# A change to a kernel

A Trainium2 kernel in Tile. Each change is traced through the code before it is run; then its result is given, and at the end why.

## The inputs

From the reference program:

~~~python
kernel_name = 'mk_seq_postln_d1_jaxref_r4_ce2c85'
~~~

The reference program's inputs, by name, type and shape:

~~~text
L0_attn_x: float32 [1, 4096, 256]
L0_attn_W_in: float32 [1024, 256]
L0_attn_W_conv: float32 [512, 1, 4]
L0_attn_b_conv: float32 [512]
L0_attn_W_dt: float32 [512, 512]
L0_attn_b_dt: float32 [512]
L0_attn_W_B: float32 [16, 512]
L0_attn_W_C: float32 [16, 512]
L0_attn_A_log: float32 [512, 16]
L0_attn_W_out: float32 [256, 512]
L0_ffn_router_weight: float32 [32, 256]
L0_ffn_e_score_bias: float32 [32]
L0_ffn_gate_up_proj: float32 [32, 256, 256]
L0_ffn_down_proj: float32 [32, 256, 128]
L0_ffn_shared_gate_w: float32 [256, 256]
L0_ffn_shared_up_w: float32 [256, 256]
L0_ffn_shared_down_w: float32 [256, 256]
~~~

## The kernel

This version passes the check below. Parts that the changes do not touch are left out, as marked.

~~~python
from contextlib import ExitStack
import concourse.bass as bass
import concourse.tile as tile
from concourse import mybir
from concourse.bass import ts
from concourse.masks import make_identity
from concourse._compat import with_exitstack
F32 = mybir.dt.float32
AF = mybir.ActivationFunctionType
ALU = mybir.AluOpType
AX = mybir.AxisListType
PSUM = bass.MemoryType.PSUM
DRAM = bass.MemoryType.DRAM
P = 128
T = 512
NB = T // P
EPS = 1e-5
NORM_MIN = 1e-12
TOP_K = 6
BIG = 1610612736.0
I32 = mybir.dt.int32
PAD = -1.2345678e33
GONE = -3.0e38
# ... lines 24 to 29 left out
def rounds(k):
    for _ in range(k):
        yield
def beside(gens, gap):
    gens, going, wait = list(gens), [], 0
    while gens or going:
        going = [g for g in going if alive(g)]
        if gens and wait <= 0:
            g = gens.pop(0)
            wait = gap
            if alive(g):
                going.append(g)
        wait -= 1
        if gens or going:
            yield
# ... lines 45 to 65 left out
):
    nc = tc.nc
    L, D = x.shape
    KD = D // P
# ... lines 70 to 75 left out
    SIZES = [T] * (L // T)
    NC = len(SIZES)
    AT = [sum(SIZES[:c]) for c in range(NC + 1)]
    E = router_t.shape[1]
    IS = sh_gate_t.shape[1]
    NSH = IS // P
    ID = D
    WT = D + 1
    RW = WT + E
    LANES = 3
    AHEAD = 2
    BANKS = 3
    MORE = 5
    SLOTS = L * TOP_K // P + E - 1
    SLOTS += SLOTS % 2
    DUMMY = float(SLOTS * P)
    QC = -(-SLOTS // P)
    NEW = T * TOP_K // P
    PLACES = [NEW * 2 // 3] + [NEW] * (NC - 2)
    PLACES.append(SLOTS - AT[NC - 1] * TOP_K // P + E)
    PLACES[-1] += -PLACES[-1] % 4
    full = [sum(PLACES[: c + 1]) for c in range(NC)]
    SURE = full[NC - 2] + PLACES[-1] // 2 // 4 * 4
    def blocks(c):
        return SIZES[c] // P
    const = ctx.enter_context(tc.tile_pool(name="const", bufs=1))
    stat = ctx.enter_context(tc.tile_pool(name="stat", bufs=1))
    q1 = ctx.enter_context(tc.tile_pool(name="q1", bufs=1))
    q2 = ctx.enter_context(tc.tile_pool(name="q2", bufs=2))
    dram = ctx.enter_context(tc.tile_pool(name="dram", bufs=2, space=DRAM))
    dr1 = ctx.enter_context(tc.tile_pool(name="dr1", bufs=1, space=DRAM))
    ps_m = ctx.enter_context(tc.tile_pool(name="ps_m", bufs=BANKS, space=PSUM))
# ... lines 108 to 115 stand in the diff
        turn[0] += 1
        return pools[turn[0] % len(pools)].tile([P, T], F32, tag="mm", name=name)
    def free():
        held[0] -= 1
    live = {}
    def take(tag, n):
        while live.get(tag, 0) >= n:
            yield
        live[tag] = live.get(tag, 0) + 1
    def give(tag):
        live[tag] -= 1
# ... lines 127 to 132 stand in the diff
            step()
    ident = const.tile([P, P], F32, tag="ident", name="ident")
    make_identity(nc, ident)
    def normalize(rows, name):
        n = len(rows)
        mv = stat.tile([P, 16, 2], F32, tag="mv", name=f"mv_{name}", bufs=2)[:, :n]
        for b, row in enumerate(rows):
            st = stat.tile([P, 6], F32, tag="bn", name=f"bn_{name}_{b}", bufs=2)
            nc.vector.bn_stats(st, row)
            nc.vector.bn_aggr(mv[:, b, :], st)
        rstd = stat.tile([P, 16], F32, tag="rstd", name=f"rstd_{name}", bufs=2)[:, :n]
# ... lines 144 to 147 left out
        nc.vector.reciprocal(rstd, rstd)
        shift = stat.tile([P, 16], F32, tag="shift", name=f"shift_{name}", bufs=2)[:, :n]
        nc.vector.scalar_tensor_tensor(
            shift, mv[:, :, 0], -1.0, rstd, ALU.mult, ALU.mult
        )
        yield
        for b, row in enumerate(rows):
            nc.scalar.activation(
                row, row, AF.Identity, bias=shift[:, b : b + 1], scale=rstd[:, b : b + 1]
            )
    def load_expert_constants():
        nc.sync.dma_start(rw, router_t.rearrange("(k p) e -> p k e", p=P))
        nc.sync.dma_start(sbias, score_bias.partition_broadcast(P))
        nc.sync.dma_start(sg_w, sh_gate_t.rearrange("(k p) i -> p k i", p=P))
        nc.sync.dma_start(su_w, sh_up_t.rearrange("(k p) i -> p k i", p=P))
        nc.sync.dma_start(sd_w, sh_down_t.rearrange("(k p) d -> p k d", p=P))
        nc.vector.tensor_scalar_mul(sd_w, sd_w, 0.5)
    rw = const.tile([P, KD, E], F32, tag="rw", name="rw")
    sbias = const.tile([P, E], F32, tag="sbias", name="sbias")
    sg_w = const.tile([P, KD, IS], F32, tag="sg_w", name="sg_w")
    su_w = const.tile([P, KD, IS], F32, tag="su_w", name="su_w")
    sd_w = const.tile([P, NSH, D], F32, tag="sd_w", name="sd_w")
# ... lines 170 to 172 left out
    nc.gpsimd.affine_select(
        upto, ones, pattern=[[1, P]], compare_op=ALU.is_ge, fill=0.0,
        base=0, channel_multiplier=-1,
    )
    rows_i = const.tile([P, L // P + 1], I32, tag="rows_i", name="rows_i")
    nc.gpsimd.iota(rows_i, pattern=[[P, L // P + 1]], base=0, channel_multiplier=1)
    place_i = const.tile([P, QC], I32, tag="place_i", name="place_i")
    nc.gpsimd.iota(place_i, pattern=[[P * P, QC]], base=0, channel_multiplier=P)
# ... lines 181 to 186 left out
    rows_f = const.tile([P, L // P + 1], F32, tag="rows_f", name="rows_f")
    nc.vector.tensor_copy(rows_f, rows_i)
    blank = const.tile([P, RW], F32, tag="blank", name="blank")
    nc.vector.memset(blank, 0.0)
    nc.vector.tensor_copy(blank[:, ID : ID + 1], rows_f[:, L // P : L // P + 1])
# ... lines 192 to 201 left out
    xs = dr1.tile([(SLOTS + 1) * P, RW], F32, tag="xs", name="xs")
    acc = [dr1.tile([L + P, D], F32, tag=f"acc{i}", name=f"acc_{i}") for i in range(LANES)]
    def bound(c):
        return AT[c + 1] * TOP_K // P + E - 1 if c < NC - 1 else SLOTS
    cleared_for = []
    def blanked(lo, hi, c):
        for j in range(lo, hi, 4):
            k = min(j + 4, hi)
            i = nc.sync.dma_start(
                xs[j * P : k * P, :].rearrange("(j p) f -> p j f", p=P),
                blank.unsqueeze(1).to_broadcast([P, k - j, RW]),
            )
            for v in puts + reads:
                tc.declare_no_dep(i.ins, v, reason="tiles not begun")
            cleared_for.append((c, i.ins))
            yield
    def cleared():
        for i in range(LANES):
            for lo in range(0 if i else L, L + P, T):
                hi = min(lo + T, L + P)
                nc.sync.dma_start(
                    acc[i][lo:hi, :].rearrange("(j p) f -> p j f", p=P),
                    blank[:, :D].unsqueeze(1).to_broadcast([P, (hi - lo) // P, D]),
# ... lines 225 to 228 left out
    puts, reads, adds = [], [], []
    def prepare(c):
        nb, Tc = blocks(c), SIZES[c]
        row = row_of[c]
        x1T = q1.tile([P, KD, T], F32, tag="x1T", name=f"x1T_{c}")
        prob = stat.tile([P, NB, E], F32, tag="prob", name=f"prob_{c}")[:, :nb]
        mask = stat.tile([P, NB, E], F32, tag="mask", name=f"mask_{c}")[:, :nb]
# ... lines 236 to 351 stand in the diff
        def sm_tile(what, shape=None):
            return stat.tile(shape or [P, E], F32, tag=what, name=f"{what}_{c}")
        before = sm_tile("before", [P, NB, E])[:, :nb]
        nc.vector.tensor_copy(before[:, 0, :], run)
        for b in range(1, nb):
# ... lines 357 to 363 stand in the diff
        nc.tensor.matmul(
            flat, upto, mask.rearrange("p b e -> p (b e)"), start=True, stop=False
        )
        nc.tensor.matmul(
# ... lines 368 to 374 stand in the diff
        nc.vector.tensor_scalar(up, pc, half, BIG, ALU.add, ALU.add)
        nc.vector.tensor_scalar_add(up, up, -BIG)
        if c < NC - 1:
            nc.vector.tensor_scalar(down, pc, -half, BIG, ALU.add, ALU.add)
# ... lines 379 to 383 left out
        nc.vector.tensor_tensor_scan(
            end, ones[:, :E], new, total[:, 0:1], ALU.mult, ALU.add
# ... lines 386 to 389 left out
        nc.vector.scalar_tensor_tensor(
            delta, opened, float(P), start, ALU.add, ALU.subtract
        )
        key = sm_tile("key", [P, NB, E])[:, :nb]
        pk3 = flat.rearrange("p (b e) -> p b e", e=E)
        def wide(t):
            return t.unsqueeze(1).to_broadcast([P, nb, E])
# ... lines 397 to 400 left out
        nc.vector.tensor_mul(key, key, mask)
        free()
        best = sm_tile("best", [P, NB, 8])[:, :nb]
        for b in range(nb):
            nc.vector.max(best[:, b, :], key[:, b, :])
        nc.vector.tensor_scalar_add(at, best, -1.0)
        threads.append(copies(c, at))
# ... lines 408 to 412 left out
        nc.vector.tensor_tensor_scan(
            fend, ones[:, :E], fin, total[:, 1:2], ALU.mult, ALU.add
        )
        nc.vector.tensor_sub(fstart, fend, fin)
        base, first = sm_tile("base_e"), sm_tile("first")
        nc.vector.tensor_sub(base, start, part)
        nc.vector.scalar_tensor_tensor(
            base, base, -DUMMY, fstart, ALU.add, ALU.subtract
        )
        nc.vector.scalar_tensor_tensor(first, part, 0.0, delta, ALU.is_gt, ALU.mult)
# ... lines 423 to 464 left out
        with nc.allow_non_contiguous_dma(reason="two short lists"):
# ... lines 466 to 478 left out
    def copies(c, at):
        row, n = row_of[c], 0
# ... lines 481 to 508 left out
    def behind_puts(ins, c):
# ... lines 510 to 513 left out
        for j in puts:
            if j.name not in puts_of[c]:
                tc.declare_no_dep(ins, j, reason="rows of full tiles")
        for name in puts_of[c]:
            tc.add_manual_dep(
                ins, name,
                mybir.DependencyInfo(mybir.DependencyClass.Sync, mybir.DependencyReason.DATA),
                reason="rows of this chunk",
            )
    def loaded(c, j, weights):
        first = full[c] - PLACES[c]
        if (j - first) % 4 == 0:
            n = min(4, full[c] - j)
            v = [
                nc.values_load_multi_w_load_instructions(
                    order_of[c][w : w + 1, j - first : j - first + n],
                    engines=[mybir.EngineType.SP]
                    + ([mybir.EngineType.PE] if w and weights is None else []),
                    min_val=0, max_val=most,
                    skip_runtime_bounds_check_because="the lists hold rows and experts",
# ... lines 534 to 538 left out
            if weights is not None:
                yield
        xt = q2.tile([P, 2, D + 1], F32, tag="xt", name=f"xt_{j}", bufs=3)
        wt = q2.tile([P, 2], F32, tag="wt", name=f"wt_{j}", bufs=8)
        gu, dn = [], []
        for i in range(2):
            if i and weights is not None:
                yield
            r, e = values[j + i]
            a = nc.sync.dma_start(xt[:, i, :], xs[bass.ds(r, P), : D + 1])
            with nc.allow_non_contiguous_dma(reason="one weight a row"):
                b = nc.sync.dma_start(
                    wt[:, i : i + 1], xs[bass.ds(r, P), bass.ds(e + WT, 1)]
                )
            behind_puts(a.ins, c)
            behind_puts(b.ins, c)
            if weights is None:
                gu.append(e)
                continue
            t = weights.tile([P, KD, 2 * P], F32, tag="gu", name=f"gu_{j + i}", bufs=6)
# ... lines 559 to 561 left out
            gu.append(t)
            t = weights.tile([P, D], F32, tag="dn", name=f"dn_{j + i}", bufs=8)
            nc.sync.dma_start(t, down_t[bass.ds(e, 1), :, :].rearrange("o p d -> p (o d)"))
            dn.append(t)
# ... lines 566 to 578 stand in the diff
        no = q2.tile([P, 2], I32, tag="no", name=f"no_{j}", bufs=8)
        nc.scalar.copy(no, xt[:, :, D])
        turned_out.add(j)
        yield
        return xT, no
    def added(j, po, wt, no, behind):
        tag, n = ("ytl", 4) if behind else ("yt", 2)
        yield from take(tag, n)
        yt = (f3 if behind else q2).tile([P, 2, D], F32, tag=tag, name=f"{tag}_{j}", bufs=n)
        for i in range(2):
            nc.scalar.mul(yt[:, i, :], po[:, i, :], wt[:, i : i + 1])
        free()
        yield
        for i in range(2):
            yield
            apart_from[0] = False
            a = nc.gpsimd.indirect_dma_start(
                out=acc[(j + i) % LANES],
# ... lines 597 to 599 left out
                compute_op=ALU.add,
            )
            adds.append(a.ins)
# ... lines 603 to 609 stand in the diff
                for k in range(KD):
                    nc.tensor.matmul(
                        pg[:, h, i, :], gu[i][:, k, ts(h, P)], xT[:, i, k, :],
# ... lines 613 to 620 stand in the diff
        hm = q2.tile([P, 2, P], F32, tag="hm", name=f"hm_{j}")
        nc.vector.scalar_tensor_tensor(gt, gt, 1.0, pg[:, 0, :, :], ALU.add, ALU.mult)
# ... lines 623 to 635 stand in the diff
        def begin(upto):
            while begun[0] < upto:
                k = begun[0]
                begun[0] += 1
# ... lines 640 to 646 stand in the diff
                yield from begin(i)
                while not stored:
                    yield
            if c not in copied or c not in order_of:
                yield from begin(i)
                while c not in copied or c not in order_of:
                    yield
                if c >= NC - 2:
                    yield from rounds(4)
            if weights is not None:
                yield from take("dn", 4)
            while i > 2 and items[i - 3][1] not in turned_out:
                yield
            st[i] = yield from loaded(c, j, weights)
            yield from begin(i + 1 - AHEAD)
            if i < AHEAD:
                yield from rounds(4)
        yield from begin(len(items))
        while any(g in threads for g in going):
            yield
    def stage(c):
        own = c < NC - 2
        return [(c, j, own) for j in range(full[c - 1] if c else 0, full[c], 2)]
    GU = KD * 2 * P
    fw = ctx.enter_context(tc.tile_pool(name="fw", bufs=1))
    wall = fw.tile([P, E, GU + D], F32, tag="wall", name="wall")
    place_in = wall.rearrange("p e i -> p (e i)")
    used = [0]
    def cut(*shape):
# ... lines 676 to 680 left out
        assert used[0] <= E * (GU + D)
# ... lines 682 to 686 left out
    def experts():
        return used[0] // (GU + D)
    taps = cut(M, TAPS, P)
    w_dt = cut(M, DI)
    scratch = cut(M, T)
    xin = cut(M, H + T)
    odd = (NC - 1) % 2
    us, dts, xTs = [None, None], [None, None], [None, None]
    us[1 - odd], dts[1 - odd], xTs[1 - odd] = cut(M, T), cut(M, T), cut(KD, T)
    bc_all = cut(T)
# ... lines 697 to 706 left out
    def walls():
# ... lines 708 to 712 left out
        for ready, until in zip(free_at, READY):
            while not ready():
                yield
            while e < until:
                nc.sync.dma_start(
                    wall[:, e, :GU].rearrange("p (k i) -> p k i", k=KD),
# ... lines 719 to 723 left out
                if not scanned:
                    yield from rounds(2)
        stored.append(True)
    qw = ctx.enter_context(tc.tile_pool(name="qw", bufs=6))
    with ExitStack() as c1:
# ... lines 729 to 733 left out
        def load_x(c):
            t = scratch.rearrange("p m t -> p (m t)")[:, : blocks(c) * D]
            t = t.rearrange("p (b d) -> p b d", d=D)
            nc.sync.dma_start(
                t, x[AT[c] : AT[c] + SIZES[c], :].rearrange("(b p) d -> p b d", p=P)
# ... lines 739 to 747 left out
        with nc.allow_non_contiguous_dma(reason="two small vectors"):
# ... lines 749 to 764 left out
        def front(c, gap):
            nb, Tc = blocks(c), SIZES[c]
            xT = xTs[c % 2]
            xT_of[c] = xT
# ... lines 769 to 779 stand in the diff
            if c:
                last = SIZES[c - 1]
                nc.gpsimd.tensor_copy(xin[:, :, 0:H], xin[:, :, last : last + H])
            yield
# ... lines 784 to 797 stand in the diff
                if not c:
                    taken = xin[:, m, : H + T]
                    nc.vector.tensor_scalar(
                        u[:, m, :], taken[:, :Tc], wcv[:, m, 0:1], bcv[:, m : m + 1],
                        ALU.mult, ALU.add,
                    )
                    for k in range(1, TAPS):
                        nc.vector.scalar_tensor_tensor(
                            u[:, m, :], taken[:, k : k + Tc], wcv[:, m, k : k + 1],
# ... lines 807 to 820 stand in the diff
            if c:
                yield from gate(c - 1)
            else:
# ... lines 824 to 828 left out
            yield
            nc.scalar.activation(u, u, AF.Silu)
            if c:
# ... lines 832 to 845 stand in the diff
            dt = dts[c % 2][:, :, :Tc]
# ... lines 847 to 860 stand in the diff
                nc.scalar.add(pd, e[:, m, :], 1.0)
                yield
                yield
                nc.vector.scalar_tensor_tensor(
                    pd, pd, -1.0, e[:, m, :], ALU.add, ALU.subtract
                )
                nc.vector.tensor_sub(dt[:, m, :], dt[:, m, :], pd)
                free()
            yield
            bcd = dram.tile([2 * NS, T], F32, tag="bcd", name=f"bcd_{c}")[:, :Tc]
            nc.sync.dma_start(bcd, bc)
            bcd_of[c] = bcd
            yield from beside([stepped(m) for m in range(M)], gap)
            for two in range(0, M, 2):
                yield
                while held[0] > len(pools) - 2:
                    yield
                lns = [bank(f"ln_{c}_{m}")[:, :Tc] for m in (two, two + 1)]
# ... lines 879 to 881 left out
                for m, ln in zip((two, two + 1), lns):
# ... lines 883 to 885 left out
                    nc.scalar.copy(dt[:, m, :], ln)
                    free()
                    stepped_to.add((c, m))
            if c + 1 < NC:
                yield from rounds(4)
                load_x(c + 1)
        def gate(c):
            while c - 1 not in z_done and c:
                yield
# ... lines 895 to 908 stand in the diff
        def last_gate():
            yield from gate(NC - 1)
            yield
            nc.scalar.activation(z_of[NC - 1], z_of[NC - 1], AF.Silu)
            gated.add(NC - 1)
        def load_rows(c):
            yield from rounds(3)
            while c and c - 1 not in copied:
                yield
            yield from rounds(1)
            row_of[c] = q1.tile([P, NB, RW], F32, tag="row", name=f"row_{c}")
            nc.sync.dma_start(
                row_of[c][:, : blocks(c), :D],
                x[AT[c] : AT[c] + SIZES[c], :].rearrange("(b p) d -> p b d", p=P),
            )
            rows_in.add(c)
        def tail(c):
            nb = blocks(c)
            threads.append(load_rows(c))
            while (c, G - 1) not in multiplied:
# ... lines 929 to 939 stand in the diff
                gts[b] = gt
            for h in range(nb // 2):
                gts = {}
                while c not in rows_in:
# ... lines 944 to 950 stand in the diff
                        nc.tensor.matmul(
                            po[:, b, :], gts[2 * h + b][:, ts(k, P)], w_out[:, k, :],
                            start=(k == 0), stop=(k == M - 1),
# ... lines 954 to 960 stand in the diff
            yield from normalize([row_of[c][:, b, :D] for b in range(nb)], f"a{c}")
            yield
            yield from prepare(c)
        def short(c):
            return SIZES[c] < T
        units = [
            (c, g, s, i) for c in range(NC) for g in range(G)
# ... lines 968 to 972 left out
        def load_bc(k, which):
            if k >= len(units) // 2:
                return
            c, g, s, _ = units[2 * k]
            t = p3.tile(
                [P, T], F32, tag="bc"[which] + "b", name=f"{'bc'[which]}b_{c}_{g}_{s}",
                bufs=3 + which,
            )
            if short(c):
                rows = bcd_of[c].rearrange("(s i w) t -> s w i t", i=2, w=2)[s, which]
                nc.sync.dma_start(
                    t.rearrange("p (i t) -> p i t", i=2), rows.partition_broadcast(P)
# ... lines 985 to 990 left out
        def row_for(q, which):
            c, g, s, i = units[q]
            t = (c_of if which else b_of)[q // 2]
            if short(c):
                t = t[:, ts(i, SIZES[c])]
                return t.unsqueeze(1).to_broadcast([P, 2, SIZES[c]])
# ... lines 997 to 999 left out
        def du_at(q):
# ... lines 1001 to 1004 left out
            du = p3.tile([P, T], F32, tag="du", name=f"du_{q}", bufs=6)
# ... lines 1006 to 1042 left out
        def summed(q):
# ... lines 1044 to 1048 left out
            if opens:
                y_of[c, g] = [
                    ps_y.tile([P, 2, DI // G], F32, tag=f"y{h}", name=f"y_{c}_{g}_{h}")
# ... lines 1052 to 1054 left out
            for j in range(k):
                for b in range(nb):
                    nc.tensor.matmul(
                        y_of[c, g][b // 2][:, b % 2, ts(m + j - 2 * g, P)],
                        hc[:, ts(j * nb + b, P)], ident,
# ... lines 1060 to 1063 left out
        def multiply(c, g):
            assert c in gated
            for h, y in enumerate(y_of.pop((c, g))):
                part = z_of[c][:, 2 * h : 2 * h + 2, ts(g, DI // G)]
                nc.vector.tensor_mul(part, y, part)
            multiplied.add((c, g))
        pt = bank("warm")
        for _ in range(8):
            for b in range(NB):
                nc.tensor.transpose(pt[:, ts(b, P)], ident, ident)
        free()
        first = front(0, 1)
# ... lines 1076 to 1079 left out
        threads.append(first)
        early = False
        while (0, G - 1) not in stepped_to:
# ... lines 1083 to 1085 left out
            elif not early:
                early = True
                nc.scalar.activation(aneg, aneg, AF.Exp)
# ... lines 1089 to 1094 left out
        load_bc(3, 0)
        exp_at(0)
        exp_at(1)
# ... lines 1098 to 1103 stand in the diff
            if g == 0 and s == 0 and i == 0:
                mains = []
                if c == 0:
                    mains += [blanks, first]
                    threads.remove(first)
                else:
                    mains.append(tail(c - 1))
# ... lines 1111 to 1117 stand in the diff
                    threads.append(last_tail)
                if 0 < c:
                    ahead = blanked(bound(c - 1), bound(c), c)
                if c == 2:
                    items = [item for c in range(NC) for item in stage(c)]
                    rest = tiles([item for item in items if item[1] < SURE])
# ... lines 1124 to 1130 stand in the diff
                load_bc(q // 2 + 3, 1)
            if q:
                keep(q - 1)
# ... lines 1134 to 1137 left out
            h = h_of.pop(q) if c + 1 == NC else h_of[q]
            n, m, k = state(q)
            nc.vector.tensor_tensor_scan(
                h, h, du_of.pop(q), hlast[:, n, m : m + 1], ALU.mult, ALU.add
# ... lines 1142 to 1145 left out
            hc = p3.tile([P, T], F32, tag="hc", name=f"hc_{q}", bufs=6)
            nc.vector.tensor_mul(parts(q, hc), parts(q, h), row_for(q, 1))
            hc_of[q] = hc
            if q and s == 0 and i == 0:
                while pending:
                    summed(pending.pop(0))
                over = units[q - 1][:2]
            pending.append(q)
            if q > 1 and s == 0 and i == 1:
                multiply(*over)
            while pending and pending[0] <= q - 3:
                summed(pending.pop(0))
            step()
            if left[c] == 6:
                drain(*mains[c > 0 :])
            if left[c] == 0 and 0 < c:
                assert not alive(ahead)
        while pending:
            summed(pending.pop(0))
# ... lines 1165 to 1175 stand in the diff
                w = wall[:, bass.ds(es[i], 1), ts(k, 2 * P)].rearrange("p o i -> p (o i)")
                nc.tensor.matmul(
                    pg[:, i].rearrange("p h t -> p (h t)"), xT[:, i, k, :], w,
# ... lines 1179 to 1185 stand in the diff
        nc.vector.scalar_tensor_tensor(gt, gt, 1.0, pg[:, :, 0, :], ALU.add, ALU.mult)
# ... lines 1187 to 1207 stand in the diff
    def rows_of(t, b, n):
        return t[b * P : (b + n) * P, :].rearrange("(p b) d -> p b d", p=P)
    def finish(b):
        part = wall[:, b : b + MANY, :].rearrange("p e i -> p (e i)")
        part = part.rearrange("p (l b d) -> p l b d", l=LANES, d=D)
        for i in range(LANES):
            nc.sync.dma_start(part[:, i], rows_of(acc[i], b, MANY))
# ... lines 1215 to 1222 left out
    while threads:
        step()
    beyond = nc.values_load_multi_w_load_instructions(
        order_of[NC - 1][0:1, SURE - full[NC - 2] : SURE - full[NC - 2] + 1], min_val=0, max_val=SLOTS * P,
        skip_runtime_bounds_check_because="the lists hold rows",
    )[1][0]
    with tc.If(beyond < SLOTS * P):
        threads.append(tiles([item for item in items if item[1] >= SURE]))
        while threads:
            step()
    most = L // P
    threads.append(beside([finish(b) for b in range(0, most, MANY)], 1))
    while threads:
        step()
def kernel(**inputs):
# ... lines 1238 to 1242 left out
    a = {k: np.asarray(v) for k, v in inputs.items()}
# ... lines 1244 to 1246 left out
    ins = {
        "x": x.reshape(-1, x.shape[-1]),
        "w_in_t": a["L0_attn_W_in"].T,
        "w_conv": a["L0_attn_W_conv"][:, 0, :],
        "b_conv": a["L0_attn_b_conv"],
        "w_dt_t": a["L0_attn_W_dt"].T,
        "b_dt": a["L0_attn_b_dt"],
        "w_bc_t": w_bc.T,
        "a_log": a["L0_attn_A_log"],
        "w_out_t": a["L0_attn_W_out"].T,
        "router_t": a["L0_ffn_router_weight"].T,
# ... lines 1258 to 1284 left out
~~~

## The check

Each version is built for the chip and then run in the instruction-level simulator with its race detector on. The run must end, and the outputs must be finite and agree with the reference within bounds. A version can fail by a data race, a semaphore race, a deadlock, NaN or inf, wrong values, a read of memory that it has not written, or a refusal by the build. The simulator fills memory that was never written with NaN and refuses most reads of bytes that still belong to an earlier tile. Tile gives a tile its slot at its first write; tiles of one tag take their slots in the order in which the code first writes them, while other ready work may be reordered; a deadlock over slots is found when the kernel is built.

## Change 1, to the kernel above

~~~diff
--- before.py
+++ after.py
@@ -108,8 +108,21 @@
     ctx.enter_context(tc.manual_schedule())
     held, turn = [0], [0]
     pools = [ps_m] * BANKS
-    def room():
-        while held[0] >= len(pools):
+    PACE, LITTLE = 2.3, 1.6
+    out_at, done_at, paced = [0.0], [0.0], [False]
+    def room(work):
+        def full_up():
+            left = out_at[0] - done_at[0]
+            return held[0] >= len(pools) or (
+                paced[0] and left > LITTLE and left + work > PACE
+            )
+        while full_up():
+            yield
+        out_at[0] += work
+    def made(at=None):
+        at = out_at[0] if at is None else at
+        yield
+        while paced[0] and done_at[0] < at - 0.01:
             yield
     def bank(name):
         held[0] += 1
@@ -127,6 +140,7 @@
     threads = []
     apart_from = [False]
     def step():
+        done_at[0] = min(out_at[0], done_at[0] + PACE)
         threads[:] = [g for g in threads if alive(g)]
     def drain(*gens):
         while any(g in threads for g in gens):
@@ -236,116 +250,123 @@
         hms = []
         x1T_of[c], hms_of[c] = x1T, hms
         def turned(k):
-            yield from room()
+            yield from room(0.8)
             pt = bank(f"pt_{c}_{k}")
             for b in range(nb):
                 nc.tensor.transpose(pt[:, ts(b, P)], row[:, b, ts(k, P)], ident)
-            yield
+            yield from made()
             nc.scalar.copy(x1T[:, k, :Tc], pt[:, :Tc])
             free()
         yield from beside([turned(k) for k in range(KD)], 1)
-        nc.scalar.copy(
-            row[:, :nb, ID : ID + 1],
-            rows_f[:, AT[c] // P : AT[c] // P + nb].unsqueeze(2),
-        )
-        yield
-        yield from room()
-        pr = bank(f"pr_{c}")
-        lg = pr[:, : nb * E].rearrange("p (b e) -> p b e", e=E)
-        for b in range(nb):
-            for k in range(KD):
-                nc.tensor.matmul(
-                    lg[:, b, :], x1T[:, k, ts(b, P)], rw[:, k, :],
-                    start=(k == 0), stop=(k == KD - 1),
-                )
-        yield
-        yield
-        mx = stat.tile([P, NB], F32, tag="mx", name=f"mx_{c}")[:, :nb]
-        nc.vector.tensor_reduce(mx, lg, AX.X, ALU.max)
-        nc.vector.tensor_sub(prob, lg, mx.unsqueeze(2).to_broadcast([P, nb, E]))
-        free()
-        yield
-        nc.scalar.activation(prob, prob, AF.Exp)
-        yield
-        sm = stat.tile([P, NB], F32, tag="sm", name=f"sm_{c}")[:, :nb]
-        nc.vector.tensor_reduce(sm, prob, AX.X, ALU.add)
-        nc.vector.reciprocal(sm, sm)
-        nc.vector.tensor_mul(prob, prob, sm.unsqueeze(2).to_broadcast([P, nb, E]))
-        score = stat.tile([P, NB, E + 2], F32, tag="score", name=f"score_{c}")[:, :nb]
-        left = stat.tile([P, NB, E + 2], F32, tag="left", name=f"left_{c}")[:, :nb]
-        top = stat.tile([P, NB, 8], F32, tag="top", name=f"top_{c}")[:, :nb]
-        nc.vector.memset(score[:, :, E:], PAD)
-        nc.vector.tensor_add(
-            score[:, :, :E], prob, sbias.unsqueeze(1).to_broadcast([P, nb, E])
-        )
-        for b in range(nb):
-            nc.vector.max(top[:, b, :], score[:, b, :E])
-        nc.vector.memset(top[:, :, TOP_K:], PAD)
-        yield
-        for b in range(nb):
-            nc.vector.match_replace(left[:, b, :], top[:, b, :], score[:, b, :], GONE)
-        nc.vector.tensor_tensor(mask, left[:, :, :E], score[:, :, :E], ALU.not_equal)
-        nc.vector.tensor_mul(prob, mask, prob)
-        sm = stat.tile([P, NB], F32, tag="psm", name=f"psm_{c}")[:, :nb]
-        nc.vector.tensor_reduce(sm, prob, AX.X, ALU.add)
-        nc.vector.tensor_scalar(sm, sm, NORM_MIN, 2.0, ALU.max, ALU.mult)
-        nc.vector.reciprocal(sm, sm)
-        nc.vector.tensor_mul(
-            row[:, :nb, WT:RW], prob, sm.unsqueeze(2).to_broadcast([P, nb, E])
-        )
-        yield from ranked(c, mask)
+        def routing():
+            nc.scalar.copy(
+                row[:, :nb, ID : ID + 1],
+                rows_f[:, AT[c] // P : AT[c] // P + nb].unsqueeze(2),
+            )
+            yield
+            yield from room(1.4)
+            pr = bank(f"pr_{c}")
+            lg = pr[:, : nb * E].rearrange("p (b e) -> p b e", e=E)
+            for b in range(nb):
+                for k in range(KD):
+                    nc.tensor.matmul(
+                        lg[:, b, :], x1T[:, k, ts(b, P)], rw[:, k, :],
+                        start=(k == 0), stop=(k == KD - 1),
+                    )
+            yield from made()
+            yield
+            mx = stat.tile([P, NB], F32, tag="mx", name=f"mx_{c}")[:, :nb]
+            nc.vector.tensor_reduce(mx, lg, AX.X, ALU.max)
+            nc.vector.tensor_sub(prob, lg, mx.unsqueeze(2).to_broadcast([P, nb, E]))
+            free()
+            yield
+            nc.scalar.activation(prob, prob, AF.Exp)
+            yield
+            sm = stat.tile([P, NB], F32, tag="sm", name=f"sm_{c}")[:, :nb]
+            nc.vector.tensor_reduce(sm, prob, AX.X, ALU.add)
+            nc.vector.reciprocal(sm, sm)
+            nc.vector.tensor_mul(prob, prob, sm.unsqueeze(2).to_broadcast([P, nb, E]))
+            score = stat.tile([P, NB, E + 2], F32, tag="score", name=f"score_{c}")[:, :nb]
+            left = stat.tile([P, NB, E + 2], F32, tag="left", name=f"left_{c}")[:, :nb]
+            top = stat.tile([P, NB, 8], F32, tag="top", name=f"top_{c}")[:, :nb]
+            nc.vector.memset(score[:, :, E:], PAD)
+            nc.vector.tensor_add(
+                score[:, :, :E], prob, sbias.unsqueeze(1).to_broadcast([P, nb, E])
+            )
+            for b in range(nb):
+                nc.vector.max(top[:, b, :], score[:, b, :E])
+            nc.vector.memset(top[:, :, TOP_K:], PAD)
+            yield
+            for b in range(nb):
+                nc.vector.match_replace(left[:, b, :], top[:, b, :], score[:, b, :], GONE)
+            nc.vector.tensor_tensor(mask, left[:, :, :E], score[:, :, :E], ALU.not_equal)
+            nc.vector.tensor_mul(prob, mask, prob)
+            sm = stat.tile([P, NB], F32, tag="psm", name=f"psm_{c}")[:, :nb]
+            nc.vector.tensor_reduce(sm, prob, AX.X, ALU.add)
+            nc.vector.tensor_scalar(sm, sm, NORM_MIN, 2.0, ALU.max, ALU.mult)
+            nc.vector.reciprocal(sm, sm)
+            nc.vector.tensor_mul(
+                row[:, :nb, WT:RW], prob, sm.unsqueeze(2).to_broadcast([P, nb, E])
+            )
+            yield from ranked(c, mask)
         def shared(i):
-            yield from room()
+            yield from room(1.9)
             pg = bank(f"spg_{c}_{i}")
             for k in range(KD):
                 nc.tensor.matmul(
                     pg[:, :Tc], sg_w[:, k, ts(i, P)], x1T[:, k, :Tc],
                     start=(k == 0), stop=(k == KD - 1),
                 )
-            yield
+            yield from made()
             gt = q1.tile([P, T], F32, tag="sg", name=f"sg_{c}_{i}")[:, :Tc]
             nc.scalar.activation(gt, pg[:, :Tc], AF.Tanh, scale=0.5)
             yield
             hm = q2.tile([P, T], F32, tag="shm", name=f"shm_{c}_{i}")[:, :Tc]
             nc.vector.scalar_tensor_tensor(hm, gt, 1.0, pg[:, :Tc], ALU.add, ALU.mult)
             free()
-            yield from room()
+            yield from room(1.9)
             pu = bank(f"spu_{c}_{i}")
             for k in range(KD):
                 nc.tensor.matmul(
                     pu[:, :Tc], su_w[:, k, ts(i, P)], x1T[:, k, :Tc],
                     start=(k == 0), stop=(k == KD - 1),
                 )
-            yield
+            yield from made()
             yield
             nc.vector.tensor_mul(hm, hm, pu[:, :Tc])
             free()
             hms.append(hm)
-        for i in range(NSH):
-            yield from shared(i)
-        for h in range(nb // 2):
-            yield
-            yield from room()
-            po = bank(f"spo_{c}_{h}").rearrange("p (b d) -> p b d", d=D)
-            for b in range(2):
-                for i in range(NSH):
-                    nc.tensor.matmul(
-                        po[:, b, :], hms[i][:, ts(2 * h + b, P)], sd_w[:, i, :],
-                        start=(i == 0), stop=(i == NSH - 1),
-                    )
-            yield
-            yield
-            base = q1.tile([P, T], F32, tag="sg", name=f"base_{c}_{h}")
-            base = base.rearrange("p (b d) -> p b d", d=D)
-            nc.vector.tensor_add(base, po, row[:, 2 * h : 2 * h + 2, :D])
-            free()
-            yield from rounds(3)
-            lo = AT[c] + 2 * h * P
-            i = nc.sync.dma_start(
-                acc[0][lo : lo + 2 * P, :].rearrange("(b p) d -> p b d", p=P), base
-            )
-            for j in adds:
-                tc.declare_no_dep(i.ins, j, reason="rows of earlier chunks")
+        def sharing():
+            for i in range(NSH):
+                yield from shared(i)
+            for h in range(nb // 2):
+                yield
+                yield from room(1.9)
+                po = bank(f"spo_{c}_{h}").rearrange("p (b d) -> p b d", d=D)
+                for b in range(2):
+                    for i in range(NSH):
+                        nc.tensor.matmul(
+                            po[:, b, :], hms[i][:, ts(2 * h + b, P)], sd_w[:, i, :],
+                            start=(i == 0), stop=(i == NSH - 1),
+                        )
+                yield from made()
+                yield
+                base = q1.tile([P, T], F32, tag="sg", name=f"base_{c}_{h}")
+                base = base.rearrange("p (b d) -> p b d", d=D)
+                nc.vector.tensor_add(base, po, row[:, 2 * h : 2 * h + 2, :D])
+                free()
+                yield from rounds(3)
+                lo = AT[c] + 2 * h * P
+                i = nc.sync.dma_start(
+                    acc[0][lo : lo + 2 * P, :].rearrange("(b p) d -> p b d", p=P), base
+                )
+                for j in adds:
+                    tc.declare_no_dep(i.ins, j, reason="rows of earlier chunks")
+        if c < NC - 1:
+            yield from beside([routing(), sharing()], 2)
+        else:
+            yield from routing()
+            yield from sharing()
     def ranked(c, mask):
         nb = blocks(c)
         at = stat.tile([P, NB, 8], I32, tag="at", name=f"at_{c}")[:, :nb]
@@ -357,7 +378,7 @@
             nc.vector.tensor_add(before[:, b, :], before[:, b - 1, :], mask[:, b - 1, :])
         nc.vector.tensor_add(run, before[:, nb - 1, :], mask[:, nb - 1, :])
         yield
-        yield from room()
+        yield from room(1.6)
         pk = bank(f"pk_{c}")
         flat = pk[:, : nb * E]
         pc = pk[:, NB * E : NB * E + E]
@@ -368,7 +389,7 @@
             flat, ones, before.rearrange("p b e -> p (b e)"), start=False, stop=True
         )
         nc.tensor.matmul(pc, ones, run, start=True, stop=True)
-        yield
+        yield from made()
         yield
         up, down = sm_tile("up"), sm_tile("down")
         half = (P - 1) / 2.0
@@ -566,13 +587,13 @@
         return xt, wt, gu, dn
     def turned_rows(j, xt):
         yield from take("xsT", 2)
-        yield from room()
+        yield from room(0.65)
         pt = bank(f"pt_{j}")
         pt4 = pt.rearrange("p (i k t) -> p i k t", i=2, k=KD)
         for i in range(2):
             for k in range(KD):
                 nc.tensor.transpose(pt4[:, i, k, :], xt[:, i, ts(k, P)], ident)
-        yield
+        yield from made()
         xT = q2.tile([P, 2, KD, P], F32, tag="xsT", name=f"xsT_{j}")
         nc.scalar.copy(xT.rearrange("p i k t -> p (i k t)"), pt)
         free()
@@ -603,7 +624,7 @@
         give(tag)
     def pair(j, xt, wt, gu, dn):
         xT, no = yield from turned_rows(j, xt)
-        yield from room()
+        yield from room(1.9)
         pg = bank(f"pg_{j}").rearrange("p (h i t) -> p h i t", h=2, i=2)
         for h in range(2):
             for i in range(2):
@@ -613,8 +634,9 @@
                         start=(k == 0), stop=(k == KD - 1),
                     )
         give("xsT")
+        at = out_at[0]
         yield from take("hm", 2)
-        yield
+        yield from made(at)
         gt = q2.tile([P, 2, P], F32, tag="gt", name=f"gt_{j}")
         nc.scalar.activation(gt, pg[:, 0, :, :], AF.Tanh, scale=0.5)
         yield
@@ -623,13 +645,13 @@
         nc.vector.tensor_mul(hm, gt, pg[:, 1, :, :])
         free()
         yield
-        yield from room()
+        yield from room(1.0)
         po = bank(f"po_{j}").rearrange("p (i d) -> p i d", i=2)
         for i in range(2):
             nc.tensor.matmul(po[:, i, :], hm[:, i, :], dn[i], start=True, stop=True)
         give("hm")
         give("dn")
-        yield
+        yield from made()
         yield from added(j, po, wt, no, False)
     def tiles(items):
         st, going, begun = {}, [], [0]
@@ -640,7 +662,7 @@
                 one = pair if items[k][2] else pair_of[0]
                 going.append(one(items[k][1], *st.pop(k)))
                 threads.append(going[-1])
-                yield from rounds(4 if items[k][2] else 3)
+                yield from rounds(3)
         for i, (c, j, own) in enumerate(items):
             weights = qw if own else None
             if not own and not stored:
@@ -769,11 +791,11 @@
             while c not in x_in:
                 yield
             def turned(k):
-                yield from room()
+                yield from room(0.8)
                 pt = bank(f"pxt_{c}_{k}")
                 for b in range(nb):
                     nc.tensor.transpose(pt[:, ts(b, P)], x_in[c][:, b, ts(k, P)], ident)
-                yield
+                yield from made()
                 nc.scalar.copy(xT[:, k, :Tc], pt[:, :Tc])
                 free()
             yield from beside([turned(k) for k in range(KD)], 1)
@@ -784,14 +806,14 @@
             u = us[c % 2][:, :, :Tc]
             u_of[c] = u
             def projected(m):
-                yield from room()
+                yield from room(1.9)
                 px = bank(f"px_{c}_{m}")[:, :Tc]
                 for k in range(KD):
                     nc.tensor.matmul(
                         px, w_in[:, k, ts(m, P)], xT[:, k, :Tc],
                         start=(k == 0), stop=(k == KD - 1),
                     )
-                yield
+                yield from made()
                 nc.scalar.copy(xin[:, m, H : H + Tc], px)
                 free()
                 yield
@@ -807,14 +829,14 @@
                             u[:, m, :], ALU.mult, ALU.add,
                         )
                     return
-                yield from room()
+                yield from room(3.6)
                 pv = bank(f"pv_{c}_{m}")[:, :Tc]
                 for k in range(TAPS):
                     nc.tensor.matmul(
                         pv, taps[:, m, k, :], xin[:, m, k : k + Tc],
                         start=(k == 0), stop=(k == TAPS - 1),
                     )
-                yield
+                yield from made()
                 nc.scalar.activation(u[:, m, :], pv, AF.Identity, bias=bcv[:, m : m + 1])
                 free()
             yield from beside([projected(m) for m in range(M)], gap)
@@ -832,14 +854,14 @@
                 nc.scalar.activation(z_of[c - 1], z_of[c - 1], AF.Silu)
                 gated.add(c - 1)
             yield
-            yield from room()
+            yield from room(3.6)
             pb = bank(f"pb_{c}")[:, :Tc]
             for k in range(M):
                 nc.tensor.matmul(
                     pb[: 2 * NS, :], w_bc[:, k, :], u[:, k, :],
                     start=(k == 0), stop=(k == M - 1),
                 )
-            yield
+            yield from made()
             bc = bc_all[: 2 * NS, :Tc]
             nc.scalar.copy(bc, pb[: 2 * NS, :])
             free()
@@ -847,14 +869,14 @@
             e = scratch[:, :, :Tc]
             dt_of[c] = dt
             def stepped(m):
-                yield from room()
+                yield from room(3.6)
                 pd = bank(f"pd_{c}_{m}")[:, :Tc]
                 for k in range(M):
                     nc.tensor.matmul(
                         pd, w_dt[:, k, ts(m, P)], u[:, k, :],
                         start=(k == 0), stop=(k == M - 1),
                     )
-                yield
+                yield from made()
                 nc.scalar.activation(dt[:, m, :], pd, AF.Relu, bias=bdt[:, m : m + 1])
                 nc.scalar.activation(e[:, m, :], pd, AF.Abs, bias=bdt[:, m : m + 1])
                 nc.scalar.activation(e[:, m, :], e[:, m, :], AF.Exp, scale=-1.0)
@@ -895,14 +917,14 @@
             z = z_all[:, : blocks(c)]
             z_of[c] = z
             def projected(b):
-                yield from room()
+                yield from room(1.9)
                 pz = bank(f"pz_{c}_{b}")
                 for k in range(KD):
                     nc.tensor.matmul(
                         pz, xT_of[c][:, k, ts(b, P)], w_in[:, k, DI:],
                         start=(k == 0), stop=(k == KD - 1),
                     )
-                yield
+                yield from made()
                 nc.scalar.copy(z[:, b, :], pz)
                 free()
             yield from beside([projected(b) for b in range(blocks(c))], 2)
@@ -929,11 +951,11 @@
                 yield
             z = z_of[c]
             def turned(b, gts):
-                yield from room()
+                yield from room(0.65)
                 pg = bank(f"pgt_{c}_{b}")
                 for k in range(M):
                     nc.tensor.transpose(pg[:, ts(k, P)], z[:, b, ts(k, P)], ident)
-                yield
+                yield from made()
                 gt = q2.tile([P, T], F32, tag="shm", name=f"gyt_{c}_{b}")
                 nc.scalar.copy(gt, pg)
                 free()
@@ -944,7 +966,7 @@
                     yield
                 yield from beside([turned(b, gts) for b in (2 * h, 2 * h + 1)], 1)
                 yield
-                yield from room()
+                yield from room(3.6)
                 po = bank(f"px1_{c}_{h}").rearrange("p (b d) -> p b d", d=D)
                 for b in range(2):
                     for k in range(M):
@@ -954,7 +976,8 @@
                         )
                 if h == nb // 2 - 1:
                     z_done.add(c)
-                yield from rounds(3 if c < NC - 1 else 2)
+                yield from made()
+                yield
                 part = row_of[c][:, 2 * h : 2 * h + 2, :D]
                 nc.vector.tensor_add(part, po, part)
                 free()
@@ -1098,6 +1121,7 @@
         joined(0)
         joined(1)
         load_expert_constants()
+        done_at[0], paced[0] = out_at[0], True
         left = {c: sum(u[0] == c for u in units) for c in range(NC)}
         for q, (c, g, s, i) in enumerate(units):
             left[c] -= 1
@@ -1111,7 +1135,7 @@
                 if c == 1:
                     mains.append(cleared())
                 if c + 1 < NC:
-                    mains.append(front(c + 1, 3))
+                    mains.append(front(c + 1, 2))
                 else:
                     mains.append(last_gate())
                     last_tail = tail(c)
@@ -1124,7 +1148,7 @@
                     threads.append(rest)
                 if c == NC - 1:
                     threads.append(walls())
-                threads.extend(mains)
+                threads[:0] = mains
             if q % 4 == 0 and 0 < c:
                 alive(ahead)
             if i == 0:
@@ -1165,11 +1189,12 @@
         step()
         multiply(NC - 1, G - 1)
         scanned.append(True)
+        paced[0] = False
     f3 = ctx.enter_context(tc.tile_pool(name="f3", bufs=3))
     pools += [ctx.enter_context(tc.tile_pool(name="ps_n", bufs=MORE, space=PSUM))] * MORE
     def through_all(j, xt, wt, es, _):
         xT, no = yield from turned_rows(j, xt)
-        yield from room()
+        yield from room(1.9)
         pg = bank(f"pg_{j}").rearrange("p (i h t) -> p i h t", h=2, i=2)
         for i in range(2):
             for k in range(KD):
@@ -1179,7 +1204,7 @@
                     start=(k == 0), stop=(k == KD - 1),
                 )
         give("xsT")
-        yield
+        yield from made()
         gt = f3.tile([P, 2, P], F32, tag="gtr", name=f"gt_{j}")
         nc.scalar.activation(gt, pg[:, :, 0, :], AF.Tanh, scale=0.5)
         yield
@@ -1187,21 +1212,21 @@
         nc.vector.tensor_mul(gt, gt, pg[:, :, 1, :])
         free()
         yield
-        yield from room()
+        yield from room(0.4)
         pt = bank(f"pht_{j}")
         for i in range(2):
             nc.tensor.transpose(pt[:, ts(i, P)], gt[:, i, :], ident)
-        yield
+        yield from made()
         hT = f3.tile([P, 2, P], F32, tag="hT", name=f"hT_{j}")
         nc.scalar.copy(hT.rearrange("p i t -> p (i t)"), pt[:, : 2 * P])
         free()
         yield
-        yield from room()
+        yield from room(1.0)
         po = bank(f"po_{j}").rearrange("p (i d) -> p i d", i=2)
         for i in range(2):
             w = wall[:, bass.ds(es[i], 1), GU:].rearrange("p o i -> p (o i)")
             nc.tensor.matmul(po[:, i, :], hT[:, i, :], w, start=True, stop=True)
-        yield
+        yield from made()
         yield from added(j, po, wt, no, True)
     MANY = 4
     pair_of.append(through_all)
~~~

### Trace

1. Hunks in order.
 - `room(work)`, `made(at)`, `PACE, LITTLE`, `out_at`, `done_at`, `paced`: host-side bookkeeping that decides when PSUM banks are taken (tag "mm") and when results are read.
 - `step()` advances `done_at` by at most 2.3.
 - `prepare`: `turned` is paced; the routing body becomes `routing()`, the shared expert becomes `sharing()`; both run through `beside(..., 2)` for `c < NC - 1`, in sequence for the last chunk. Tags prob, mask, score, left, top, sg, shm, row, acc[0].
 - `ranked`, `turned_rows`, `pair`, `front`, `gate`, `tail`, `through_all`: `room()` gains a number, one `yield` becomes `made()`; in `tail`, `rounds(3 if c < NC - 1 else 2)` also becomes `made()` plus `yield`.
 - `begin`: 4 rounds become 3 for own items. `front(c + 1, 3)` becomes gap 2.
 - `paced` goes True before the scan loop, False after it; `threads[:0] = mains` replaces `extend`.

2. Can the pacing itself stop progress? `room` waits only if `held[0] >= len(pools)` or if `paced[0] and left > LITTLE and left + work > PACE`. Take work 3.6 with left 3.6: refused. After one `step`, done rises by 2.3 and left is 1.3, below 1.6, so it is admitted and left becomes 4.9. Two more steps give 2.6 and 0.3. `min(out_at[0], ...)` never overshoots. `made` waits for `done_at >= at - 0.01`; `at` is fixed when the generator starts, while `done_at` climbs each step until it reaches `out_at >= at`. So every `made` ends in finitely many steps. Work above PACE is not stuck, because left at or below 1.6 admits it. Closed for the counters.

3. Who reads the counters unpaced? Before the loop `paced[0]` is False, so `made()` is one `yield`, equal to the old line. At the switch `done_at[0], paced[0] = out_at[0], True` makes every pending `made` true at once. After the scan, `paced[0] = False` restores single yields, so the code after the scan keeps its old spacing. For the last tail, old `rounds(2)` equals `made()` plus `yield`. Every `room(` call shown receives its argument; whether a call sits in an omitted line cannot be seen.

4. Names inside the new closures. `routing` assigns `pr, lg, mx, sm, score, left, top` locally; it reads `row, prob, mask, x1T, nb, c` from `prepare`, none of which it rebinds. `left` in `full_up` is its own. `sharing` rebinds `i`, `base`, `po`, `lo`; each is assigned before its use. `shared` appends to `hms`, made in `prepare`. In `pair`, `at = out_at[0]` follows the pg matmuls and precedes `take("hm", 2)`; another thread's work does not move it. In `ranked`, `at` is a tile, but `made()` is called there without it. Closed.

5. Data between `routing` and `sharing`. Both read `x1T`, written by the finished `beside([turned...])`. `routing` writes `row[:, :nb, ID : ID + 1]` and `row[:, :nb, WT:RW]`, columns D and D+1 on; `sharing` reads `row[..., :D]`. Disjoint columns, and Tile tracks both. Tags: sg and shm are written only on the sharing side, the stat tags only on the routing side. `shared(i)` still runs one i after another, so sg (q1, one buffer) is consumed by the DVE op before the next tanh. `hms` are read by spo only after both are appended. Closed.

6. Could `row` be replaced under `sharing`? `load_rows(c)` waits for `c - 1 in copied`, not for the base add. Formerly `sharing` began after `ranked` had started the `copies` thread; now it begins about two rounds after `routing`. Its reads of `row` thus move earlier relative to `copied`. The last chunk has no successor. The change helps here.

7. Does the base store into `acc[0]` still precede scatter-adds to the same rows? The store carries `declare_no_dep(i.ins, j)` for every j already in `adds`, so an add of this chunk's rows traced before it would be unordered. Adds of chunk c need `copied` and `order_of`, both after `ranked`, then load, transpose, pg, po. For `c < NC - 1` the store moves earlier against `ranked`. Items of NC-2 and NC-1 also wait on `stored`, which `walls` appends at its end. The last chunk runs routing then sharing as before, and its tail starts on `multiply(NC - 1, G - 1)`, directly followed by `paced[0] = False`; pacing cannot delay that store. Closed.

8. PSUM: does a bank reader end up past its bank? Every `bank` still pairs with one `free()`, and the DVE or ACT reader is traced before `free()`. `made` delays readers only; the semaphores come from Tile, not from these counters. At most three held banks on `ps_m` hold as before. `lns` takes two banks without `room`, guarded by `held[0] > len(pools) - 2`, so it needs held at most 1. Mains now come first in `threads`, so `front` is polled ahead of the expert pairs; a permanent wait would need others to hold two banks at every poll, while each holder frees in finite steps and the pacing limits issue. Also `out_at` is not raised there, harmless.

9. Is `multiply`'s `assert c in gated` met? `front(c+1)` must finish `gate(c)` before the first group of chunk c ends. Charges before that: xT turned 0.8 per k, four projections at 1.9 + 3.6 = 22, four gate projections 7.6; ahead of the gate, `tail(c-1)` costs 4 × 0.65 + 2 × 3.6 = 9.8 (taking M = 4). About 41 in all, 18 steps at 2.3; the tail's routing and sharing can add some 15, near 25 steps. The step count of a group is in the omitted `units` lines. Gap 2 rather than 3 and mains-first push the front ahead. Tight but not shown to miss.

10. Ring tags of `pair`: faster `begin` (3 rounds) with possibly delayed pairs. xt has 3 buffers, guarded by `items[i - 3][1] not in turned_out`; dn by `take("dn", 4)` with 8 buffers of two per pair; xsT and hm by `take`. gu has 6 buffers, three pairs, guarded only by `turned_out`, which precedes the pg matmuls by a yield and `room(1.9)`. Can the gu DMA of pair i be traced before pair i-3's matmuls? Yes, if that `room` is refused. Then the DMA must wait for that release. The matmuls need xT and gu, already loaded, and not that DMA, so this is a delay unless another chain closes it. The same window existed with `room()` refusing on banks. No cycle is found.

11. Forecast. No operand, shape, tile or space use changes; only tracing order does. The riskiest accesses are the base store under declared non-dependence, closed by the `stored` wait and unchanged last-chunk spacing, and the gu reuse. Remaining doubt lies in the gated assertion and a slot cycle. A pass is the likelier result.

Verdict before the run: it passes the check (chance of passing: 73 in 100).

### Result

The version deadlocked.

~~~text
DeadlockException: Deadlock detected!
Tile gu_44_7352 (needed by I-7353, InstDMACopy from kernel.py::580) is waiting for a slot of tag 'gu' of pool 'qw' (bufs=6); all of that tag's slots are held by gu_38_6639, gu_39_6665, gu_40_6799, gu_41_6828, gu_42_7177, gu_43_7211.
Tile spu_3_1_7565 (needed by I-7566, InstMatmult from kernel.py::330) is waiting for a slot of tag 'mm' of pool 'ps_m' (bufs=3); all of that tag's slots are held by pd_5_1_7450, pk_3_7543, spg_3_1_7522.
If the tiles on a line above must be live at the same time, raise bufs= for their tag or give some of them another tag.
  line 1306, in kernel: with _tile.TileContext(nc) as tc:
~~~

## Trying a fix

Step 10 saw the window but wrongly ruled out a cycle. `gu_44` needs a slot; pairs 38, 40 and 42 hold all six. `turned_rows` marks 38 in `turned_out` before `pair` passes the new `room(1.9)`, which pacing and `threads[:0] = mains` can keep refused. The sync-queue load of `gu_44` is thus traced before `pg_38`. Later loads queue behind it, likely those of `load_bc`; the scan's Vector work then stalls, and with it the releases of `pd_5_1`, `pk_3` and `spg_3_1`. `spu_3_1` blocks TensorE ahead of `pg_38`. In a hand-ordered kernel a load must follow the tracing of the last use of its slots, unless neither that use nor anything ahead of it can wait on the load or on work behind it. Counting `gu` pairs, as `dn` already is, supplies that and keeps the pacing; `xt` is already covered by `turned_out`.

~~~diff
--- before.py
+++ after.py
@@ -635,4 +635,5 @@
                     )
         give("xsT")
+        give("gu")
         at = out_at[0]
         yield from take("hm", 2)
@@ -678,4 +679,5 @@
             if weights is not None:
                 yield from take("dn", 4)
+                yield from take("gu", 3)
             while i > 2 and items[i - 3][1] not in turned_out:
                 yield
~~~

Three counted pairs fill the six `gu` buffers, so a fourth load is traced only after the oldest pair's `pg` matmuls. When item i loads, pair i-3 has already begun, and it gives `gu` before it takes `hm`; the new wait can therefore end. No space or operand changes. The later loads shift the tracing order, so the gated assertion or another slot cycle that this deadlock hid remains possible. Chance of passing: 77 in 100.

The patched version passed the check.

The run confirms that counting `gu` pairs removes the deadlock; it does not show which queue carried the block, and the patched version was not run on a chip. That `gu_44` uses the sync queue and that `load_bc` queues behind it are guesses at left-out lines: the `nc.sync` load printed there is for `short(c)`, false with these `SIZES`. The patch cures the fault, giving up only the loader's lead over `pg`.

## Why change 1 failed

Tile gives a slot at a tile's first write, so in a hand-ordered kernel a load that reuses a slot has to be written after the slot's last reader, unless neither that reader nor anything ahead of it can wait on the load or on work behind it. Before the change only lead time protected this: unrefused, a pair begun at step s wrote `pg` about s+2, while `rounds(4)` held the loader until s+4. `rounds(3)`, paced `room` and mains-first polling cut into that margin, in shares that the run does not show, until `gu_44` was written first.

On a chip. The build stops while the instructions are being ordered, so no program exists and nothing reaches a chip.

The trace in hindsight. Step 10 found the window and dropped it: "this is a delay unless another chain closes it". It never followed what stands behind the blocked load, or behind a matmul that waits for a bank. "The same window existed" ignored the margin. Counting `begin(i + 1 - AHEAD)` for 42 would have shown that pair 38 can start as late as just before 44 loads; only a wait for `copied` or `order_of` at 40 starts it sooner. Step 10 had also set `dn`, counted by `take`, beside `gu`, guarded only by `turned_out`; the patched version gives `gu` the same kind of count.

Step 8's "each holder frees in finite steps" and step 2's closure concern only the Python generators; they say nothing of whether a written reader can be scheduled. Step 8's "`made` delays readers only" is false: a generator writes its next matmuls only after `made`, so the one in `turned_rows` also delays the pair's `pg` matmuls, which release `gu`. The other doubt, step 9's assertion, did not fire: the patched version passed with it in place.

To carry over. When a change delays the consumers of a rotating buffer in a hand-ordered kernel, or brings its loads forward, count the steps from the event that admits the next load to the write of the last reader of the slot it reuses. A guard on an earlier stage, such as `turned_out`, does not prove that this reader has been written.
